# A change to a kernel

A Trainium2 kernel in raw Bass. Each change is traced through the code before it is run; then its result is given, and at the end why.

## The inputs

From the reference program:

~~~python
kernel_name = 'mk_decoder_postln_d1_seqx_r4_81af96'
~~~

The reference program's inputs, by name, type and shape:

~~~text
x: float32 [4, 512, 512]
ctx_2048: float32 [4, 512, 512]
L0_attn_W_K: float32 [16, 128, 512]
L0_attn_W_Q: float32 [16, 128, 512]
L0_attn_W_V: float32 [16, 128, 512]
L0_attn_W_O: float32 [512, 2048]
L0_xattn_gamma: float32 []
L0_ffn_W_g: float32 [2048, 512]
L0_ffn_W_u: float32 [2048, 512]
L0_ffn_W_d: float32 [512, 2048]
~~~

## The kernel

This version passes the check below. Parts that the changes do not touch are left out, as marked.

~~~python
import math
from contextlib import ExitStack
from dataclasses import dataclass
import numpy as np
import concourse.bass as bass
from concourse import mybir
F32 = mybir.dt.float32
F32R = mybir.dt.float32r
BF16 = mybir.dt.bfloat16
ALU = mybir.AluOpType
ACT = mybir.ActivationFunctionType
AX = mybir.AxisListType
P = 128
B, S, D = 4, 512, 512
H, DH = 16, 128
XH, XD = 8, 64
HID = 2048
NT = S // P
# ... lines 19 to 24 left out
LN_EPS = 1e-5
FFN_EPS = 1e-8
ROUND = 1.5 * 2.0 ** 23
def chunk_of(x, c):
    return x.rearrange("p (n c) -> p c n", c=NC)[:, c, :]
class Norm:
    def __init__(self, ctx, nc, name):
        sb = lambda n, shape: ctx.enter_context(nc.sbuf_tensor(f"{name}_{n}", shape, F32))
        self.stats = sb("stats", [P, NT, 6])
        self.mv = sb("mean_var", [P, NT, 2])
        self.var = sb("var_eps", [P, NT])
        self.rstd = sb("rstd", [P, NT])
        sem = lambda n: ctx.enter_context(nc.semaphore(f"{name}_{n}"))
# ... lines 38 to 40 left out
        self.rstd_ready = sem("rstd_ready")
        self.done = sem("done")
# ... lines 43 to 51 left out
    for sem in sems:
        nc.vector.memset(k.unused[:, k.started:k.started + 1], 0.0).then_inc(sem, 1)
        k.started += 1
class Plan:
# ... lines 56 to 60 left out
    def at(self, name, kib, shape, dt=F32):
# ... lines 62 to 69 left out
class ContextRows:
    def __init__(self, ctx, nc, context, gamma):
        sb = lambda n, shape: ctx.enter_context(nc.sbuf_tensor(n, shape, F32))
        sem = lambda n: ctx.enter_context(nc.semaphore(n))
# ... lines 74 to 82 left out
        self.scaled, self.split_hi, self.split_done = sem("ctx_scaled"), sem("ctx_hi"), sem("ctx_split")
# ... lines 84 to 90 left out
    def split(self, nc, pool, halves, k, n):
# ... lines 92 to 95 left out
        nc.gpsimd.tensor_scalar(raw, raw, XSCALE, 1.0, ALU.mult, ALU.mult).then_inc(self.scaled, 1)
        wait_apart(pool, k, self.scaled, n + 1)
        nc.gpsimd.tensor_scalar(halves[:, 0, :], raw, 1.0, 1.0, ALU.mult, ALU.mult).then_inc(self.split_hi, 1)
        wait_apart(pool, k, self.split_hi, n + 1)
        nc.gpsimd.tensor_tensor(halves[:, 1, :], raw, halves[:, 0, :].bitcast(F32), ALU.subtract).then_inc(self.split_done, 1)
# ... lines 101 to 107 left out
    def load_gamma(self, sp):
        sp.dma_start(self.gamma[:], self.gamma_in[None, :].to_broadcast([P, 1])).then_inc(self.gamma_loaded, 16)
class Signs:
    def __init__(self, ctx, nc):
        sem = lambda n: ctx.enter_context(nc.semaphore(n))
# ... lines 113 to 115 left out
    def make_room(self, plan):
        self.gT, self.uT = [plan.at(f"w{n}T", 76 + 16 * i, [P, NC, HID], BF16) for i, n in enumerate("gu")]
# ... lines 118 to 121 left out
def norm_stats(nc, dve, k, norm, tiles, eps, n, first=False):
    if not first:
        wait_apart(dve, k, norm.done, n)
    for t, x in enumerate(tiles):
        last = nc.vector.bn_stats(norm.stats[:, t, :], x)
    last.then_inc(norm.stats_done, 1)
    norm_var(nc, dve, k, norm, eps, n)
def norm_var(nc, dve, k, norm, eps, n):
    wait_apart(dve, k, norm.stats_done, n + 1)
    for t in range(NT):
        last = nc.vector.bn_aggr(norm.mv[:, t, :], norm.stats[:, t, :])
    last.then_inc(norm.aggr_done, 1)
    dve.wait_ge(norm.aggr_done, n + 1)
    nc.vector.tensor_scalar(norm.var[:], norm.mv[:, :, 1], eps, None, ALU.add).then_inc(norm.var_ready, 1)
def norm_apply(nc, dve, norm, tiles, outs, n, each=False):
    dve.wait_ge(norm.rstd_ready, n + 1)
    for t, x in enumerate(tiles):
        last = nc.vector.tensor_scalar(outs[t], x, norm.mv[:, t, 0:1], norm.rstd[:, t:t + 1],
                                       ALU.subtract, ALU.mult)
        if each or t == NT - 1:
            last.then_inc(norm.done, 1)
def stats_tile(nc, dve, norm, x, t, n):
    if t == 0 and n > 0:
        dve.wait_ge(norm.done, n)
    last = nc.vector.bn_stats(norm.stats[:, t, :], x)
    if t == NT - 1:
        last.then_inc(norm.stats_done, 1)
def apply_tile(nc, dve, norm, x, out, t, n):
    if t == 0:
        dve.wait_ge(norm.rstd_ready, n + 1)
    last = nc.vector.tensor_scalar(out, x, norm.mv[:, t, 0:1], norm.rstd[:, t:t + 1], ALU.subtract, ALU.mult)
    if t == NT - 1:
        last.then_inc(norm.done, 1)
def norm_tiles(acc, b):
    return [acc[:, b * NT + t, :] for t in range(NT)]
def norm_gpsimd(nc, pool, norm, minus_half, n):
    pool.wait_ge(norm.var_ready, n + 1)
    nc.gpsimd.tensor_tensor(norm.rstd[:], norm.var[:], minus_half[:], ALU.pow).then_inc(norm.rstd_ready, 1)
def attention(nc, ctx, plan, banks, x_in, wk, wq, wv, wo, wg, wu, wd, acc, signs, rows, k, norm, cross):
    x_v = x_in.rearrange("b (t p) d -> p (b t) d", p=P)
    E, R = 4, 32
# ... lines 163 to 175 left out
    sem = lambda n: ctx.enter_context(nc.semaphore(n))
    halves_of = lambda n, kib, step, shape: [plan.at(f"{n}_{p}", kib + step * i, shape, F32R) for i, p in enumerate(("hi", "lo"))]
    raw = dict(zip(("wk", "wq", "wv", "wo"), rows.nat))
    xT = halves_of("xT", 0, 32, [P, NC, B * S])
    wT = {n: halves_of(f"{n}T", kib, 2, [P, D]) for n, kib in (("wk", 64), ("wq", 68), ("wv", 72), ("wo", 84))}
    w_turned = {n: plan.at(f"{n}_turned", 76 + 2 * i, [P, D]) for i, n in enumerate(raw)}
# ... lines 182 to 184 left out
    probs = plan.at("probs", 100, [P, NPAIR])
    turned = plan.at("turned", 105, [P, E, SLAB])
    placed = [plan.at("placed", 112, [P, E, SLAB]), plan.at("placed_last", 76, [P, E, SLAB])]
    f_turned = plan.at("f_turned", 119, [P, D])
    sign_gu = [plan.at(f"sign_{n}", 121 + i, [P, NC, P], BF16) for i, n in enumerate("gu")]
    sign_d = plan.at("sign_d", 123, [P, D])
    halves = plan.at("ctx_halves", 125, [P, 2, D], F32R)
    pT = [halves_of(f"pT{i}", 129 + 10 * i, 5, [P, E, PCOLS]) for i in range(2)]
    v = [halves_of(f"v{i}", 149 + 4 * i, 2, [P, NT, E, R]) for i in range(2)]
# ... lines 194 to 197 left out
    scratch = [nc.dram_tensor(f"turned_scratch{i}", (P, E, SLAB), F32).ap() for i in range(2)]
# ... lines 199 to 206 left out
    w_hi = {n: sem(f"{n}_hi") for n in raw}
    w_lo = {n: sem(f"{n}_lo") for n in raw}
    f_loaded = {n: sem(f"{n}_loaded") for n in ("wg", "wu", "wd")}
    f_turn, signed, signs_kept = sem("ffn_turned"), sem("ffn_signed"), signs.kept
    xt_full, xt_hi, xt_lo = sem("xt_full"), sem("xt_hi"), sem("xt_lo")
# ... lines 212 to 224 left out
    def load_projection(eng, name, w, h):
        w_h = w[bass.ds(h, 1), :, :].rearrange("o (a s) (e j) -> e s (o a) j", s=R, e=E)
        for e in range(E):
            eng.dma_start(raw[name][e * R:(e + 1) * R, :].rearrange("s (a j) -> s a j", a=E),
                          w_h[e]).then_inc(w_loaded[name], 16)
    def load_output(eng, h):
        for e in range(E):
            eng.dma_start(raw["wo"][e * R:(e + 1) * R, :].rearrange("s (g r) -> s g r", r=R),
                          wo[:, bass.ds(h * DH + e * R, R)].rearrange("(g s) r -> s g r", s=R)).then_inc(w_loaded["wo"], 16)
    def load_gate_up(eng, name, h):
        w, slot = {"wg": (wg, 0), "wu": (wu, 1)}[name]
        w_h = w[bass.ds(h * P, P), :].rearrange("(a s) (e j) -> e s a j", s=R, e=E)
        for e in range(E):
            eng.dma_start(raw_ffn[e * R:(e + 1) * R, slot, :].rearrange("s (a j) -> s a j", a=E),
                          w_h[e]).then_inc(f_loaded[name], 16)
    def load_down(eng, h):
        for e in range(E):
            eng.dma_start(raw_ffn[e * R:(e + 1) * R, 0, :].rearrange("s (g r) -> s g r", r=R),
                          wd[:, bass.ds(h * P + e * R, R)].rearrange("(g s) r -> s g r", s=R)).then_inc(f_loaded["wd"], 16)
    def sync(sp):
        def exchange(i, par, loads=None, landing=0):
# ... lines 246 to 250 left out
            if landing:
                sp.wait_ge(w_lo["wo"], H)
# ... lines 253 to 256 left out
            for c in range(E):
                sp.dma_start(placed[landing][c * R:(c + 1) * R, :, :],
                             scratch[par][:, c, :].rearrange("(a r) x -> r a x", a=E)).then_inc(landed, 16)
# ... lines 260 to 270 left out
        for name, w in (("wk", wk), ("wq", wq), ("wv", wv)):
# ... lines 272 to 283 left out
        def loads(h, b, more):
            if not more:
                for name in {1: ("wk", "wq"), 2: ("wv",), 3: ("wo",)}.get(b, ()) if h < H - 1 else ():
# ... lines 287 to 294 left out
            if b == 1 and more:
                wait_apart(sp, k, w_turn["wq"], h + 2)
                load_projection(sp, "wk", wk, h + 2)
                load_projection(sp, "wq", wq, h + 2)
            if b == 2:
                wait_apart(sp, k, f_turn, h * 3 + 2)
                load_down(sp, h)
# ... lines 302 to 338 left out
    def by_chunk(x):
        return x.rearrange("p (a c s) -> p c a s", a=E, c=NC)
    def weight_views(name, part):
# ... lines 342 to 345 left out
        return by_chunk(tmp), out.rearrange("p (c a s) -> p c a s", c=NC, a=E)
    def gpsimd(pool):
        def weight_lo(name, n):
            pool.wait_ge(w_hi[name], n)
            tmp, out = weight_views(name, 1)
            hi = weight_views(name, 0)[1]
            nc.gpsimd.tensor_tensor(out, tmp, hi.bitcast(F32), ALU.subtract).then_inc(w_lo[name], 1)
        def halves_lo(i, par, landing=0):
            pool.wait_ge(pv_hi, i * 2 + 1)
            nc.gpsimd.tensor_tensor(v[par][1][:], landed_values(landing), v[par][0][:].bitcast(F32), ALU.subtract).then_inc(v_lo, 1)
            pool.wait_ge(pv_hi, i * 2 + 2)
            nc.gpsimd.tensor_tensor(pT[par][1][:], landed_probs(landing), pT[par][0][:].bitcast(F32), ALU.subtract).then_inc(p_lo, 1)
        make_constants(nc, pool, k)
        for name in ("wk", "wq", "wv"):
            weight_lo(name, 1)
        halves_lo(0, 0)
        def step(h, b):
            if b == 0:
                weight_lo("wk", h + 2)
# ... lines 365 to 368 left out
            if b == 0:
                weight_lo("wq", h + 2)
# ... lines 371 to 379 left out
        halves_lo(FIRST + 2, 0, 1)
        norm_gpsimd(nc, pool, norm, k.minus_half, 0)
        halves_lo(FIRST + 3, 1)
        rows.split(nc, pool, halves, k, H - 1)
# ... lines 384 to 393 stand in the diff
                                            start=(n == 1), stop=(n == 3 * NC))
            last.then_inc(full, 1)
        def scores():
            for t in range(NT):
# ... lines 398 to 401 left out
        def values_product(i, b, bank):
# ... lines 403 to 411 left out
            for j in range(NT):
                for vp, pp in SPLIT:
                    n += 1
                    last_mm = nc.tensor.matmul(bank[:, j * P:S].rearrange("p (t a s) -> p t a s", a=E, s=R),
# ... lines 416 to 419 left out
        def output_product(i, second=0):
            pe.wait_ge(z_lo, i + 2)
            for t in range(NT):
                if isinstance(i, int) and i > FIRST:
                    pe.wait_ge(o_added, (i - 1) * NT + (t + 1))
                for n, (zp, wp) in enumerate(SPLIT):
                    last_mm = nc.tensor.matmul(s_bank[t][:], zT[second][zp][:, t * P:(t + 1) * P], wT["wo"][wp][:],
# ... lines 427 to 429 left out
        for name in BEGIN:
            what, n = name[0], int(name[1:])
            if what == "x":
                pe.wait_ge(x_loaded[n], 16)
                if n in (5, 7):
                    pe.wait_ge(xt_lo, (n + 1) // 3)
                elif n > NT and n % 2 == 0:
                    pe.wait_ge(xt_lo, n - 1)
# ... lines 438 to 441 left out
                last.then_inc(xt_full, 1)
            elif what == "s":
                pe.wait_ge(q_lo, n + 1)
                pe.wait_ge(xt_lo, (n + 2) * NT)
# ... lines 446 to 457 stand in the diff
            new = nb == 0
            pe.wait_ge(k_lo, i + AHEAD)
            if new:
                pe.wait_ge(w_lo["wk"], h + 2)
            project("wk", nb, k_bank, k_full)
            values_product(i, b, z_bank)
            pe.wait_ge(q_lo, i + AHEAD)
            if new:
                pe.wait_ge(w_lo["wq"], h + 2)
            project("wq", nb, q_bank, q_full)
            if b == 0:
                pe.wait_ge(w_lo["wo"], h + 1)
# ... lines 470 to 472 left out
            if new:
                pe.wait_ge(w_lo["wv"], h + 2)
            project("wv", nb, v_bank, v_full)
# ... lines 476 to 483 left out
        project("wk", B - 1, k_bank, k_full)
        pe.wait_ge(q_lo, ITEMS - 1)
        project("wq", B - 1, q_bank, q_full)
        pe.wait_ge(v_turn, ITEMS - 1)
        project("wv", B - 1, v_bank, v_full)
# ... lines 489 to 492 left out
        pe.wait_ge(w_lo["wo"], H)
# ... lines 494 to 513 left out
    def scalar(act):
        def hi(out, bank, done):
            nc.scalar.copy(out, bank[:]).then_inc(done, 1)
        def weight_hi(name, n):
            act.wait_ge(w_turn[name], n)
            tmp, out = weight_views(name, 0)
            nc.scalar.copy(out, tmp).then_inc(w_hi[name], 1)
# ... lines 521 to 526 left out
        def halves_hi(i, par, landing=0):
            act.wait_ge(landed, i * (16 * E) + 16 * E)
            nc.scalar.copy(v[par][0][:], landed_values(landing)).then_inc(pv_hi, 1)
            nc.scalar.copy(pT[par][0][:], landed_probs(landing)).then_inc(pv_hi, 1)
        def sign(h, m):
            act.wait_ge(f_turn, h * 3 + (m + 2))
            act.wait_ge(signs_kept, h * 48 + 1)
            if m < 2:
                out, x = sign_gu[m][:].rearrange("p c (a s) -> p c a s", a=E), by_chunk(f_turned[:])
            else:
                out, x = sign_d[:], f_turned[:]
            nc.scalar.activation(out, x, ACT.Sign).then_inc(signed, 1)
        load_projection(act, "wk", wk, 0)
        act.wait_ge(k.cleared, 1)
        nc.scalar.copy(k.unused[:, 15:16], k.ones[:, 0:1])
        load_projection(act, "wq", wq, 0)
# ... lines 543 to 554 stand in the diff
            elif what == "k":
                act.wait_ge(k_full, n + 1)
                hi(kT[0][:], k_bank, k_hi)
            elif what == "q":
                act.wait_ge(q_full, n + 1)
                hi(qT[0][:], q_bank, q_hi)
            elif what == "s" and n < 2:
# ... lines 562 to 564 left out
        def step(h, b):
# ... lines 566 to 569 left out
            if b == 0:
                weight_hi("wk", h + 2)
                weight_hi("wo", h + 1)
            if b == 1:
                weight_hi("wv", h + 2)
# ... lines 575 to 581 left out
            if b == 0:
                weight_hi("wq", h + 2)
# ... lines 584 to 594 left out
        weight_hi("wo", H)
# ... lines 596 to 614 left out
    def vector(dve):
        def lo(parts, bank, hi_done, n, done):
            dve.wait_ge(hi_done, n)
            nc.vector.tensor_tensor(parts[1][:], bank[:], parts[0][:].bitcast(F32), ALU.subtract).then_inc(done, 1)
        def turn_views(out, x, chunked):
            if not chunked:
                return out, x
            return out.rearrange("p (a c s) -> p a c s", a=E, c=NC), x.rearrange("p (a r c) -> p a c r", a=E, c=NC)
        def turn_weight(name, n):
            if not isinstance(n, int) or n > 1:
                dve.wait_ge(w_lo[name], n - 1)
            dve.wait_ge(w_loaded[name], n * (16 * E))
            nc.vector.transpose(*turn_views(w_turned[name][:], raw[name][:], name != "wo")).then_inc(w_turn[name], 1)
        def turn_ffn(name, h, m):
            dve.wait_ge(signed, h * 3 + m + 1)
            dve.wait_ge(f_loaded[name], h * (16 * E) + 16 * E)
            nc.vector.transpose(*turn_views(f_turned[:], raw_ffn[:, m % 2, :], m < 2)).then_inc(f_turn, 1)
        def rows_of_scores(i, par):
            for t in range(NT):
                wait_apart(dve, k, scores_full, i * NT + (t + 1))
                n = (t + 1) * P
                nc.vector.tensor_tensor_reduce(
                    out=probs[:, s_at[t]:s_at[t] + n], in0=s_bank[t][:, 0:n],
                    in1=k.mask[:, S - n:S], scale=-SCALE, scalar=3.0e38, op0=ALU.add, op1=ALU.min,
                    accum_out=low[:, par, t:t + 1]).then_inc(logits_ready, 1)
        def turn_probs(i, par):
            for t, j, n in TURNS:
                dve.wait_ge(exp_done, i * NT + (t + 1))
                at = s_at[t] + j * P
                first = p_at[j] + t - j
                step = p_at[j + 1] - 1 - p_at[j] if n == 2 else 1
                last = nc.vector.transpose(
                    turned[:, :, 0:PCOLS].rearrange("p c (n s) -> p n c s", s=R)[:, first:first + step * (n - 1) + 1:step],
                    probs[:, at:at + n * P].rearrange("p (n c r) -> p n c r", c=E, r=R))
            last.then_inc(p_turn, 1)
        def turn_v(i, par):
            dve.wait_ge(v_full, i + 1)
            if not isinstance(i, int) or i > 0:
                dve.wait_ge(written, i * 16)
            nc.vector.transpose(turned[:, :, PCOLS:SLAB].rearrange("p c (j s) -> p j c s", j=NT),
                                v_bank[:].rearrange("p (j c r) -> p j c r", c=E, r=R)).then_inc(v_turn, 1)
        dve.wait_ge(k.ready, 1)
        start_at_one(nc, k, z_lo, signed, signs_kept, f_turn, rows.split_done)
# ... lines 658 to 667 stand in the diff
                    turn_weight("wo", 1)
                dve.wait_ge(xt_hi, n + 1)
# ... lines 670 to 675 stand in the diff
                if n > 0:
                    turn_probs(n - 1, (n - 1) % 2)
                lo(qT, q_bank, q_hi, n + 1, q_lo)
            elif what == "v":
                turn_v(n, n % 2)
            elif what == "s":
                rows_of_scores(n, n)
        def add_outputs(i, b):
# ... lines 684 to 686 left out
            for t in range(NT):
                dve.wait_ge(o_full, i * NT + (t + 1))
                nc.vector.scalar_tensor_tensor(out=acc[:, b * NT + t, :], in0=s_bank[t][:], scalar=recip[:, b, t:t + 1],
                                               in1=acc[:, b * NT + t, :], op0=ALU.mult, op1=ALU.add).then_inc(o_added, 1)
        def step(h, b):
            i = h * B + b
            if b < 3:
                turn_weight(("wk", "wv", "wo")[b], h + 2)
# ... lines 695 to 697 left out
            if b == 0:
                turn_weight("wq", h + 2)
# ... lines 700 to 725 left out
        norm_stats(nc, dve, k, norm, norm_tiles(acc, 0), LN_EPS, 0, first=True)
# ... lines 727 to 768 left out
def cross_attention(nc, ctx, plan, bank, acc, source, norm1, quant, signs, k):
# ... lines 770 to 772 left out
    ITEMS, UNITS = B * XH, B * XH * NT
    PAIRS = XH // 2
    sb = lambda n, shape, dt=F32: ctx.enter_context(nc.sbuf_tensor(n, shape, dt))
    sem = lambda n: ctx.enter_context(nc.semaphore(n))
    probs = [plan.at(f"xprobs{i}", 8 * i, [P, NT, S]) for i in range(4)]
    val = [plan.at(f"val_{p}", 32 + 16 * i, [P, NT, PAIRS, 4, XD], F32R) for i, p in enumerate(("hi", "lo"))]
    cp = [plan.at(f"cp{i}", 64 + 4 * i, [P, 2, D], F32R) for i in range(2)]
    xs = [plan.at(f"xs{i}", 72 + 2 * i, [P, D], F32R) for i in range(2)]
    pT = [plan.at(f"xpT_{p}", 131 + 8 * i, [P, NT, S], F32R) for i, p in enumerate(("hi", "lo"))]
    z_gamma = plan.at("z_gamma", 147, [P, D])
# ... lines 783 to 786 left out
    z_bank, score_bank, pt_bank = [bank[0], bank[3]], bank[1:3], bank[4:8]
# ... lines 788 to 793 left out
    recip_ready, probs_ready = sem("xrecip_ready"), sem("xprobs_ready")
    pt_full, pt_hi, pt_lo = sem("xpt_full"), sem("xpt_hi"), sem("xpt_lo")
    z_full, z_scaled, z_added = sem("xz_full"), sem("xz_scaled"), sem("xz_added")
    BEGIN_BANKS = (bank[1], bank[2], bank[3], bank[0])
    def bank_of(v):
# ... lines 799 to 810 stand in the diff
        return h % 2 == 1 and exists(b + 1, B)
    def pair_ends(b, h):
        return h % 2 == 1 and exists(b * XH + h, ITEMS - 1)
    def value_bank(b, pair):
        return score_bank[pair % 2] if b < 0 else pt_bank[NT - 1]
    def is_item(b, h, *item):
        return (b, h) == item
    def normalises(b):
        return b + 2 < B
    def tile_of(b, t):
        return acc[:, b * NT + t, :]
    def batches(eng, step):
        for b in range(B):
            for h in range(XH):
# ... lines 825 to 842 left out
    def sync(sp):
        def step(b, h):
            m = b * XH + h
# ... lines 846 to 850 left out
            if is_item(b, h, B - 2, 0):
# ... lines 852 to 862 left out
    def apply_norm(dve, b, t):
        tile = tile_of(b, t)
        nc.vector.tensor_scalar(tile, tile, norm1.mv[:, t, 0:1], norm1.rstd[:, t:t + 1], ALU.subtract, ALU.mult).then_inc(applied, 1)
    def queries_lo(pool, b, pair):
        wait_apart(pool, k, x_hi, b * PAIRS + pair)
        nc.gpsimd.tensor_tensor(x_parts[:, 1, :].bitcast(F32R), tile_of(b, pair), x_parts[:, 0, :], ALU.subtract).then_inc(x_lo, 1)
    def normalise(pool, m, q):
        wait_apart(pool, k, recip_ready, m + 1)
        for t in range(NT):
            nc.gpsimd.tensor_scalar(probs[q][:, t, :], probs[q][:, t, :], recip[:, q, t:t + 1], 1.0,
                                    ALU.mult, ALU.mult).then_inc(probs_ready, 1)
    def begin_gpsimd(pool):
        queries_lo(pool, 0, 1)
        normalise(pool, 0, 0)
        normalise(pool, 1, 1)
# ... lines 878 to 883 stand in the diff
                nb, nh = ahead(b, h, 4)
# ... lines 885 to 894 stand in the diff
                wait_apart(pool, k, z_scaled, b * PAIRS + (h // 2 + 3))
                tile = tile_of(b, h // 2)
                nc.gpsimd.tensor_tensor(tile, z_gamma[:], tile, ALU.add).then_inc(z_added, 1)
# ... lines 898 to 903 stand in the diff
        pe.wait_ge(nat_loaded[pair], b * 16 + 32)
        for j in range(NT):
            last = nc.tensor.transpose(to[:, j * P:(j + 1) * P], nat[pair][:, j * P:(j + 1) * P], k.ident[:])
        last.then_inc(vt_full, 1)
# ... lines 908 to 942 left out
    def tensor(pe):
        def step(b, h):
            m = b * XH + h
# ... lines 946 to 985 left out
    def queries_hi(act, b, pair):
# ... lines 987 to 990 left out
        nc.scalar.copy(x_parts[:, 0, :].bitcast(F32R), tile_of(b, pair)).then_inc(x_hi, 1)
# ... lines 992 to 1007 left out
    def scalar(act):
        def step(b, h):
            m = b * XH + h
# ... lines 1011 to 1028 left out
    def pair_lo(dve, b, pair):
        dve.wait_ge(vt_hi, (b + 1) * PAIRS + (pair + 1))
        nc.vector.tensor_tensor(values_of(val[1], pair), transposed(b, pair), values_of(val[0], pair).bitcast(F32),
                                ALU.subtract).then_inc(vt_lo, 1)
    def values_lo(dve, pair):
        pair_lo(dve, -1, pair)
    def first_queries_lo(dve):
        dve.wait_ge(norm1.rstd_ready, 1)
        tile = acc[:, 0, :]
        nc.vector.tensor_scalar(tile, tile, norm1.mv[:, 0, 0:1], norm1.rstd[:, 0:1], ALU.subtract, ALU.mult).then_inc(first_applied, 1)
        for h in range(2):
# ... lines 1040 to 1042 left out
            nc.vector.scalar_tensor_tensor(out=xs[h][other, :], in0=acc[rows, 0, :], scalar=1.0, in1=xs[h][rows, :].bitcast(F32),
                                           op0=ALU.mult, op1=ALU.subtract).then_inc(first_lo, 1)
# ... lines 1045 to 1049 left out
    def turned_lo(dve, u, jt):
        dve.wait_ge(pt_hi, u + 1)
        nc.vector.tensor_tensor(pT[1][:, jt, :], pt_bank[jt][:], pT[0][:, jt, :].bitcast(F32), ALU.subtract).then_inc(pt_lo, 1)
# ... lines 1053 to 1055 left out
    def norm1_stats(dve, b, t):
        if t == 0:
            wait_apart(dve, k, applied, b * NT - 1)
        last = nc.vector.bn_stats(norm1.stats[:, t, :], tile_of(b, t))
        if t == NT - 1:
            last.then_inc(norm1.stats_done, 1)
    def begin_vector(dve):
        start_at_one(nc, k, z_scaled, z_scaled, z_added)
        for v in range(3, S_AHEAD):
# ... lines 1065 to 1078 left out
            if v == S_AHEAD - 1:
                norm_var(nc, dve, k, norm1, LN_EPS, 1)
        dve.wait_ge(source.gamma_loaded, 16)
    def vector(dve):
        def beside(b, u):
            if normalises(b):
                if u in NORM1_STATS:
# ... lines 1086 to 1121 stand in the diff
                u = m * NT + j
                if exists(u + S_AHEAD, UNITS):
                    tile_max(dve, u + S_AHEAD, (h + (j + S_AHEAD) // NT) % 4, (j + S_AHEAD) % NT)
                if exists(u + PT_AHEAD, UNITS):
                    turned_lo(dve, u + PT_AHEAD, (j + PT_AHEAD) % NT)
                if j == 2 and exists(m + 2, ITEMS):
                    reciprocals(dve, m + 2, (h + 2) % 4)
                if j == 1 and h < NT and exists(b + 1, B):
                    dve.wait_ge(norm1.rstd_ready, b + 2)
# ... lines 1131 to 1137 left out
        nc.vector.scalar_tensor_tensor(out=tile, in0=z_bank[(PAIRS - 1) % 2][:], scalar=source.gamma[:, 0:1], in1=tile,
                                       op0=ALU.mult, op1=ALU.add).then_inc(z_added, 1)
    begin = CrossBegin(cp, begin_sync, clear_values, apply_norm, begin_gpsimd, transpose_values, scores, begin_tensor,
                       values_hi, first_queries_hi, begin_scalar, values_lo, first_queries_lo, row_max, begin_vector)
    end = CrossEnd(exp_done, UNITS, pt_full, z_scaled, z_added, B * PAIRS, lambda h: ((B - 1) * XH + h + 1) * NT)
    return Programs(sync, gpsimd, tensor, scalar, vector), begin, end
class Quantiser:
    E, R = 4, 32
    def __init__(self, ctx, nc, plan, acc, k, norm2, norm_q):
        sb = lambda n, shape, dt=F32: ctx.enter_context(nc.sbuf_tensor(n, shape, dt))
        sem = lambda n: ctx.enter_context(nc.semaphore(n))
        self.nc, self.acc, self.k, self.norm2, self.norm_q = nc, acc, k, norm2, norm_q
        self.xhat = plan.at("xhat", 108, [P, NT, D])
        self.scaled = plan.at("scaled", 116, [P, NT, D])
        self.turned = plan.at("x_turned", 116, [P, self.E, NC, NT, self.R], BF16)
        self.xq = plan.at("xq", 124, [P, NT, D], BF16)
        self.row_step = [plan.at("row_step0", 128, [P, S]), plan.at("row_step1", 64, [P, S])]
        self.xqT = [plan.at(f"xqT{i}", 149 + 4 * i, [P, self.E, NC, P], BF16) for i in range(2)]
        self.amax = sb("amax", [P, NT])
        self.per_unit = sb("steps_per_unit", [P, NT])
        self.steps = [sb(f"quant_steps{i}", [P, self.R]) for i in range(2)]
        self.steps_turned = sb("steps_turned", [P, self.R])
# ... lines 1160 to 1165 stand in the diff
        self.written, self.xqt_landed, self.row_landed = sem("xq_written"), sem("xqt_landed"), sem("row_step_landed")
    def tiles_of(self, b):
        return norm_tiles(self.acc, b)
    def normed(self, b, t):
        return self.acc[:, b * NT + t, :]
    def hat(self, b, t):
        return self.xhat[:, t, :]
    def clear_steps(self, pool):
        for x in self.steps:
            last = self.nc.gpsimd.memset(x[:], 0.0)
        last.then_inc(self.cleared, 1)
    def stats(self, dve, norm, b, t):
        if norm is self.norm_q and t == 0:
            dve.wait_ge(self.norm2.done, b + 1)
# ... lines 1180 to 1187 stand in the diff
            last.then_inc(self.amax_ready, 1)
    def levels(self, dve, b):
        if b == 0:
            dve.wait_ge(self.cleared, 1)
        dve.wait_ge(self.amax_ready, b + 1)
        self.nc.vector.tensor_scalar(self.steps[b % 2][:, 0:NT], self.amax[:], 1.0 / 127.0, None, ALU.mult)
        self.nc.vector.reciprocal(self.per_unit[:], self.amax[:]).then_inc(self.recip_done, 1)
        dve.wait_ge(self.recip_done, b + 1)
        self.nc.vector.tensor_scalar(self.per_unit[:], self.per_unit[:], 127.0, None, ALU.mult).then_inc(self.per_unit_ready, 1)
    def scale_tile(self, dve, b, t):
        if t == 0:
            dve.wait_ge(self.per_unit_ready, b + 1)
            if b > 0:
                dve.wait_ge(self.written, b * 32)
        last = self.nc.vector.tensor_scalar(self.scaled[:, t, :], self.xhat[:, t, :], self.per_unit[:, t:t + 1], ROUND,
                                            ALU.mult, ALU.add)
        if t == NT - 1:
# ... lines 1205 to 1211 stand in the diff
    def turn_steps(self, dve, b):
# ... lines 1213 to 1219 stand in the diff
        if t == NT - 1:
            last.then_inc(self.x_turn, 1)
    def send(self, sp, b):
        sp.wait_ge(self.step_turn, b + 1)
        sp.dma_start(self.step_scratch, self.steps_turned[:]).then_inc(self.written, 16)
        sp.wait_ge(self.x_turn, b + 1)
# ... lines 1226 to 1237 stand in the diff
    E, R = quant.E, quant.R
    TILES = B * NHT
    SETS = 5
    AHEAD_FROM = TILES - 8
    sem = lambda n: ctx.enter_context(nc.semaphore(n))
    wdT = plan.at("wdT_f32r", 0, [P, NHT * D], F32R)
    gate = [plan.at(f"gate{i}", 32 + 2 * i, [P, S]) for i in range(2)]
    silu = [plan.at(f"silu{i}", 36 + 2 * i, [P, S]) for i in range(2)]
    prod = [plan.at(f"prod{i}", 40 + 2 * i, [P, S]) for i in range(2)]
    pT = [[plan.at(f"prod{i}_{p}", 44 + 4 * i + 2 * n, [P, S], F32R) for n, p in enumerate(("hi", "lo"))] for i in range(SETS)]
    g_bank, u_bank, y_bank = bank[0:2], bank[2:4], bank[4:8]
# ... lines 1249 to 1254 left out
    def tokens(x):
        return x.rearrange("p (a t r) -> p a t r", a=E, r=R)
# ... lines 1257 to 1259 left out
            eng.wait_ge(y_full, (b + 1) * NT)
        else:
            eng.wait_ge(down_done, b * (NHT - 1) + t + 1)
    def sync(sp):
        def load_down(q):
# ... lines 1265 to 1275 stand in the diff
                if b > 0:
                    sp.wait_ge(gate_ready, b * NHT)
                quant.land(sp, b + 1)
            if b > 0:
                sp.wait_ge(norm3.done, b)
                sp.dma_start(out_v[:, (b - 1) * NT:b * NT, :], acc[:, (b - 1) * NT:b * NT, :]).then_inc(stored, 16)
        for t in range(NT):
            sp.wait_ge(norm3.done, B + t)
# ... lines 1284 to 1286 left out
    def gpsimd(pool):
        def split_lo(n):
            pool.wait_ge(p_hi, n + 1)
            nc.gpsimd.tensor_tensor(pT[n % SETS][1][:], prod[n % 2][:], pT[n % SETS][0][:].bitcast(F32), ALU.subtract).then_inc(p_lo, 1)
        for n in range(TILES):
            b, t = divmod(n, NHT)
            if b + 1 < B and t == N2_VAR:
                norm_gpsimd(nc, pool, quant.norm2, k.minus_half, b + 1)
            if b + 1 < B and t == NQ_VAR:
                norm_gpsimd(nc, pool, quant.norm_q, k.minus_half, b + 1)
            if b > 0 and t == N3_VAR:
                norm_gpsimd(nc, pool, norm3, k.minus_half, b - 1)
            split_lo(n)
        for t in range(NT):
            pool.wait_ge(norm3.var_ready, B - 1 + t + 1)
            nc.gpsimd.tensor_tensor(norm3.rstd[:, t:t + 1], norm3.var[:, t:t + 1], k.minus_half[:, t:t + 1], ALU.pow).then_inc(norm3.rstd_ready, 1)
            pool.wait_ge(norm3.rstd_ready, B - 1 + t + 1)
            nc.gpsimd.tensor_scalar(shift[:, t:t + 1], norm3.mv[:, t, 0:1], norm3.rstd[:, t:t + 1], -1.0, ALU.mult, ALU.mult).then_inc(shifted, 1)
    def tensor(pe):
        def gate_up(n):
            b, t = divmod(n, NHT)
            if t == 0:
                pe.wait_ge(quant.xqt_landed, (b + 1) * 16 * E)
# ... lines 1310 to 1317 left out
            for w, to in ((gT, g_bank[n % 2]), (uT, u_bank[n % 2])):
                for c in range(NC):
                    last = nc.tensor.matmul(to[:].rearrange("p (a x) -> p a x", a=E), w[:, c, t * P:(t + 1) * P],
# ... lines 1321 to 1358 left out
    def scalar(act):
# ... lines 1360 to 1366 left out
        for t in range(NT):
            x = quant.tiles_of(B - 1)[t]
            act.wait_ge(shifted, t + 1)
            nc.scalar.activation(x, x, ACT.Identity, bias=shift[:, t:t + 1], scale=norm3.rstd[:, t:t + 1]).then_inc(norm3.done, 1)
    def vector(dve):
        def product(n):
# ... lines 1373 to 1375 left out
            nc.vector.tensor_tensor(prod[n % 2][:].rearrange("p (t a r) -> p a t r", a=E, r=R), tokens(u_bank[n % 2][:]),
                                    tokens(silu[n % 2][:]), ALU.mult).then_inc(prod_ready, 1)
        def add_outputs(b):
            tiles = quant.tiles_of(b)
            for t in range(NT):
                dve.wait_ge(y_full, b * NT + t + 1)
                nc.vector.scalar_tensor_tensor(out=tiles[t], in0=y_bank[t][:], scalar=quant.steps[b % 2][:, t:t + 1],
                                               in1=tiles[t], op0=ALU.mult, op1=ALU.add).then_inc(y_added, 1)
        def last_output(t):
            x = quant.tiles_of(B - 1)[t]
            dve.wait_ge(y_full, (B - 1) * NT + t + 1)
            nc.vector.scalar_tensor_tensor(out=x, in0=y_bank[t][:], scalar=quant.steps[(B - 1) % 2][:, t:t + 1],
                                           in1=x, op0=ALU.mult, op1=ALU.add).then_inc(y_added, 1)
            if t == 0:
                dve.wait_ge(norm3.done, B - 1)
            dve.wait_ge(y_added, (B - 1) * NT + t + 1)
            nc.vector.bn_stats(norm3.stats[:, t, :], x).then_inc(norm3.stats_done, 1)
            dve.wait_ge(norm3.stats_done, B - 1 + t + 1)
            nc.vector.bn_aggr(norm3.mv[:, t, :], norm3.stats[:, t, :]).then_inc(norm3.aggr_done, 1)
            dve.wait_ge(norm3.aggr_done, B - 1 + t + 1)
            nc.vector.tensor_scalar(norm3.var[:, t:t + 1], norm3.mv[:, t, 1:2], LN_EPS, None, ALU.add).then_inc(norm3.var_ready, 1)
        def normed_tiles(step, norm, eps, b, t):
            if t == 0:
                for x in range(3):
                    quant.stats(dve, norm, b, x)
            if t == 1:
                quant.stats(dve, norm, b, 3)
                norm_var(nc, dve, k, norm, eps, b)
            if t == 2:
                for x in range(3):
                    quant.apply(dve, norm, step, b, x)
            if t == 3:
                quant.apply(dve, norm, step, b, 3)
        def quantise_beside(b, t):
            normed_tiles(quant.normed, quant.norm2, LN_EPS, b, t)
            normed_tiles(quant.hat, quant.norm_q, FFN_EPS, b, t - 3)
            if t == 6:
                for x in range(2):
                    quant.tile_amax(dve, b, x)
            if t == 7:
                for x in range(2, NT):
                    quant.tile_amax(dve, b, x)
                quant.levels(dve, b)
            if t == 8:
                for x in range(NT):
                    quant.scale_tile(dve, b, x)
                quant.turn_steps(dve, b)
            if t == 9:
                for x in range(NT):
                    quant.round_tile(dve, b, x)
                quant.turn_tile(dve, b, 0)
            if t == 10:
                for x in range(1, NT):
                    quant.turn_tile(dve, b, x)
        def norm3_beside(b, t):
            tiles = quant.tiles_of(b)
            if t == 11:
                dve.wait_ge(y_added, (b + 1) * NT)
                for x in range(3):
                    stats_tile(nc, dve, norm3, tiles[x], x, b)
            if t == 12:
                stats_tile(nc, dve, norm3, tiles[3], 3, b)
                norm_var(nc, dve, k, norm3, LN_EPS, b)
# ... lines 1439 to 1443 left out
        for n in range(TILES):
            b, t = divmod(n, NHT)
            if t == 0:
                dve.wait_ge(quant.row_landed, 16 * (b + 1))
            dve.wait_ge(gu_full, n + 1)
            nc.vector.tensor_tensor(gate[n % 2][:], g_bank[n % 2][:], quant.row_step[b % 2][:], ALU.mult).then_inc(gate_ready, 1)
            if b + 1 < B:
                quantise_beside(b + 1, t)
# ... lines 1452 to 1459 left out
class Constants:
    def __init__(self, ctx, nc):
# ... lines 1462 to 1465 left out
        self.minus_half = sb("minus_half", [P, NT])
# ... lines 1467 to 1471 left out
def make_constants(nc, pool, k):
    for x, value in ((k.ident, 0.0), (k.mask, 0.0), (k.ones, 1.0), (k.minus_half, -0.5)):
# ... lines 1474 to 1481 left out
def decoder_layer(nc, x, context, wk, wq, wv, wo, gamma, wg, wu, wd, out):
    with ExitStack() as ctx:
        acc = ctx.enter_context(nc.sbuf_tensor("acc", [P, B * NT, D], F32))
        k = Constants(ctx, nc)
        norms = [Norm(ctx, nc, n) for n in ("norm1", "norm2", "normq", "norm3")]
# ... lines 1487 to 1490 left out
        quant = Quantiser(ctx, nc, plan, acc, k, norms[1], norms[2])
        bank = [ctx.enter_context(nc.psum_tensor(f"bank{i}", [P, 512], F32)) for i in range(8)]
        cross, begin, end = cross_attention(nc, ctx, plan, bank, acc, rows, norms[0], quant, signs, k)
        self_attention = attention(nc, ctx, plan, bank, x, wk, wq, wv, wo, wg, wu, wd, acc, signs, rows, k, norms[0], begin)
        feed_forward = ffn(nc, ctx, plan, bank, acc, signs, out, quant, k, norms[3], end)
# ... lines 1496 to 1538 left out
~~~

## The check

Each version is built for the chip and then run in the instruction-level simulator with its race detector on. The run must end, and the outputs must be finite and agree with the reference within bounds. A version can fail by a data race, a semaphore race, a deadlock, NaN or inf, wrong values, a read of memory that it has not written, or a refusal by the build. The simulator fills memory that was never written with NaN and refuses most reads of bytes that still belong to an earlier tile. The race detector takes semaphore waits and drains, with what follows from them, as order. Queue order serves between TensorE's matmuls and transposes, except in the row-tile case below; on another engine it does not order a compute instruction's write after an earlier compute instruction's read, whatever the distance. It also counts as data races, when nothing orders them, two engines on one PSUM bank and 32-partition quadrant, reads included; two matmuls from different row tiles of one tiling mode into one bank and quadrant; and two Pool instructions in which different Q7 cores both read or both write the same 16 partitions, the cores being counted from each operand's start partition. A wait on an engine's compute instruction covers its earlier compute instructions. Most reads of SBUF or PSUM bytes last written under another tensor's name are refused, padding included.

## Change 1, to the kernel above

~~~diff
--- before.py
+++ after.py
@@ -384,10 +384,13 @@
         pool.wait_ge(rows.split_done, H + 1)
         cross.begin_gpsimd(pool)
     def tensor(pe):
-        def project(name, b, bank, full):
+        def project(name, b, bank, full, first=False):
             w = wT[name]
             n = 0
             for wp, xp in SPLIT:
+                if first:
+                    pe.wait_ge((w_lo if wp else w_hi)[name], 1)
+                    pe.wait_ge(xt_lo if xp else xt_hi, NT)
                 for c in range(NC):
                     n += 1
                     last = nc.tensor.matmul(bank[:], w[wp][:, c * P:(c + 1) * P], xT[xp][:, c, b * S:(b + 1) * S],
@@ -446,12 +449,10 @@
                 scores()
             else:
                 full, free, bank = {"k": (k_full, k_lo, k_bank), "q": (q_full, q_lo, q_bank), "v": (v_full, v_turn, v_bank)}[what]
-                if n == 0:
-                    pe.wait_ge(w_lo["w" + what], 1)
-                else:
+                if n > 0:
                     pe.wait_ge(free, n)
-                pe.wait_ge(xt_lo, (n + 1) * NT)
-                project("w" + what, n, bank, full)
+                    pe.wait_ge(xt_lo, (n + 1) * NT)
+                project("w" + what, n, bank, full, n == 0)
         def step(h, b):
             i = h * B + b
             nb = (b + AHEAD) % B
@@ -543,12 +544,11 @@
         for name in BEGIN:
             what, n = name[0], int(name[1:])
             if what == "x":
-                if n == 2:
-                    weight_hi("wk", 1)
                 act.wait_ge(xt_full, n + 1)
                 nc.scalar.copy(xT[0][:, :, n * P:(n + 1) * P],
                                X_BANK[n][:].rearrange("p (c n) -> p c n", n=P)).then_inc(xt_hi, 1)
                 if n == 3:
+                    weight_hi("wk", 1)
                     weight_hi("wq", 1)
                 if n == 4:
                     weight_hi("wv", 1)
@@ -658,10 +658,8 @@
         for name in BEGIN:
             what, n = name[0], int(name[1:])
             if what == "x":
-                if n == 1:
+                if n == 2:
                     turn_weight("wk", 1)
-                if n == 3:
-                    turn_weight("wq", 1)
                 if n == 4:
                     turn_weight("wv", 1)
                 if n == 8:
@@ -670,6 +668,8 @@
                 cols = slice(n * P, (n + 1) * P)
                 nc.vector.tensor_tensor(xT[1][:, :, cols], X_BANK[n][:].rearrange("p (c n) -> p c n", n=P),
                                         xT[0][:, :, cols].bitcast(F32), ALU.subtract).then_inc(xt_lo, 1)
+                if n == 3:
+                    turn_weight("wq", 1)
             elif what == "k":
                 lo(kT, k_bank, k_hi, n + 1, k_lo)
             elif what == "q":
@@ -799,12 +799,8 @@
         return BEGIN_BANKS[v % 4] if v < S_AHEAD else score_bank[v % 2]
     def ahead(b, h, d):
         return b + (h + d) // XH, (h + d) % XH
-    QUANT_FROM = B - 2
-    GAP = 2 * NT + 1
-    NQ_AT, AMAX_AT = GAP + NT, 2 * (GAP + NT)
-    LEVELS_AT = AMAX_AT + NT
-    SCALE_AT = LEVELS_AT + 1
-    ROUND_AT, TURN_AT = SCALE_AT + NT, SCALE_AT + 2 * NT
+    QUANT_FROM = XH + 1
+    N2_POW, N2_APPLY, NQ_STATS, NQ_POW, NQ_APPLY, AMAX, ROUNDED, TURN = 1, 2, 4, 7, 8, 10, 14, 16
     def exists(n, limit):
         return 0 <= n < limit
     def values_follow(b, h):
@@ -878,6 +874,17 @@
         norm_gpsimd(nc, pool, norm1, k.minus_half, 1)
         pool.wait_ge(norm1.rstd_ready, 2)
     def gpsimd(pool):
+        def quantise_beside(pool, i):
+            if i == N2_POW:
+                norm_gpsimd(nc, pool, quant.norm2, k.minus_half, 0)
+            if 0 <= i - N2_APPLY < NT:
+                quant.apply_beside(pool, quant.norm2, quant.normed, 0, i - N2_APPLY)
+            if i == NQ_POW:
+                norm_gpsimd(nc, pool, quant.norm_q, k.minus_half, 0)
+            if 0 <= i - NQ_APPLY < NT:
+                quant.apply_beside(pool, quant.norm_q, quant.hat, 1, i - NQ_APPLY)
+            if 0 <= i - ROUNDED < NT:
+                quant.round_beside(pool, i - ROUNDED)
         def step(b, h):
             m = b * XH + h
             if h % 2 == 0 and exists(m + 4, ITEMS):
@@ -885,10 +892,6 @@
                 queries_lo(pool, nb, nh // 2)
             if is_item(b, h, 1, 1):
                 quant.clear_steps(pool)
-            if is_item(b, h, QUANT_FROM, 2):
-                norm_gpsimd(nc, pool, quant.norm2, k.minus_half, 0)
-            if is_item(b, h, QUANT_FROM, 6):
-                norm_gpsimd(nc, pool, quant.norm_q, k.minus_half, 0)
             if exists(m + 2, ITEMS):
                 normalise(pool, m + 2, (h + 2) % 4)
             if pair_ends(b, h):
@@ -898,6 +901,7 @@
             if normalises(b) and h == XH - 1:
                 norm_gpsimd(nc, pool, norm1, k.minus_half, b + 2)
                 pool.wait_ge(norm1.rstd_ready, b + 3)
+            quantise_beside(pool, m - QUANT_FROM)
         batches(pool, step)
     def transpose_pair(pe, b, pair):
         to = value_bank(b, pair)[:]
@@ -1086,36 +1090,31 @@
                     norm1_stats(dve, b + 2, NORM1_STATS.index(u))
                 if u == NORM1_VAR:
                     norm_var(nc, dve, k, norm1, LN_EPS, b + 2)
-                return
-            v = (b - QUANT_FROM) * XH * NT + u
-            if v % NT == 2:
-                return
-            n = v // NT * (NT - 1) + min(v % NT, 2)
-            if n == 0:
+            quantise_beside(dve, b * XH + u // NT - QUANT_FROM, u % NT)
+        def quantise_beside(dve, i, j):
+            if i == 0 and j == 0:
                 dve.wait_ge(z_added, PAIRS + 1)
                 dve.wait_ge(signs.kept, H * 48 + 1)
                 dve.wait_ge(source.halves_kept, H * 16)
-            quantise_beside(dve, n)
-        def quantise_beside(dve, n):
-            for norm, at, eps, stage in ((quant.norm2, 0, LN_EPS, quant.normed), (quant.norm_q, NQ_AT, FFN_EPS, quant.hat)):
-                if 0 <= n - at < NT:
-                    quant.stats(dve, norm, 0, n - at)
-                if n - at == NT:
-                    norm_var(nc, dve, k, norm, eps, 0)
-                if 0 <= n - at - GAP < NT:
-                    quant.apply(dve, norm, stage, 0, n - at - GAP)
-            if 0 <= n - AMAX_AT < NT:
-                quant.tile_amax(dve, 0, n - AMAX_AT)
-            if n == LEVELS_AT:
+            if i == 0:
+                quant.stats(dve, quant.norm2, 0, j)
+            if i == N2_POW and j == 0:
+                norm_var(nc, dve, k, quant.norm2, LN_EPS, 0)
+            if 0 <= i - NQ_STATS < NT and j == 0:
+                quant.wait_beside(dve, quant.norm2.done, 0, i - NQ_STATS)
+                stats_tile(nc, dve, quant.norm_q, tile_of(0, i - NQ_STATS), i - NQ_STATS, 0)
+            if i == NQ_POW and j == 1:
+                norm_var(nc, dve, k, quant.norm_q, FFN_EPS, 0)
+            if 0 <= i - AMAX < NT and j == 0:
+                quant.wait_beside(dve, quant.norm_q.done, 1, i - AMAX)
+                quant.tile_amax(dve, 0, i - AMAX)
+            if i == AMAX + NT - 1 and j == 1:
                 quant.levels(dve, 0)
-            if 0 <= n - SCALE_AT < NT:
-                quant.scale_tile(dve, 0, n - SCALE_AT)
-            if 0 <= n - ROUND_AT < NT:
-                quant.round_tile(dve, 0, n - ROUND_AT)
-            if n == TURN_AT:
+            if 0 <= i - TURN < NT and j == 0:
+                quant.wait_beside(dve, quant.xq_ready, 2, i - TURN)
+                quant.turn_tile(dve, 0, i - TURN)
+            if i == TURN and j == 1:
                 quant.turn_steps(dve, 0)
-            if 0 <= n - TURN_AT < NT:
-                quant.turn_tile(dve, 0, n - TURN_AT)
         def step(b, h):
             m = b * XH + h
             for j in range(NT):
@@ -1160,6 +1159,7 @@
         self.x_scratch = nc.dram_tensor("x_turned_scratch", (P, self.E, NC * NT * self.R), BF16).ap()
         self.step_scratch = nc.dram_tensor("steps_scratch", (P, self.R), F32).ap()
         self.cleared = sem("steps_cleared")
+        self.beside_half, self.beside_done = sem("quant_half_done"), sem("quant_tile_done")
         self.amax_ready, self.recip_done, self.per_unit_ready = sem("amax_ready"), sem("amax_recip_done"), sem("per_unit_ready")
         self.scaled_ready, self.xq_ready = sem("scaled_ready"), sem("xq_ready")
         self.x_turn, self.step_turn = sem("xq_turned"), sem("steps_turn_done")
@@ -1180,8 +1180,29 @@
         stats_tile(self.nc, dve, norm, self.normed(b, t), t, b)
     def apply(self, dve, norm, out, b, t):
         apply_tile(self.nc, dve, norm, self.normed(b, t), out(b, t), t, b)
+    def wait_beside(self, dve, done, stage, t):
+        if t == NT - 1:
+            dve.wait_ge(done, 1)
+        else:
+            dve.wait_ge(self.beside_done, stage * (NT - 1) + t + 1)
+    def apply_beside(self, pool, norm, out, stage, t):
+        x = out(0, t)
+        if t == 0:
+            pool.wait_ge(norm.rstd_ready, 1)
+        self.nc.gpsimd.tensor_scalar(x, self.normed(0, t), norm.mv[:, t, 0:1], 1.0, ALU.subtract, ALU.mult).then_inc(self.beside_half, 1)
+        pool.wait_ge(self.beside_half, stage * NT + t + 1)
+        self.nc.gpsimd.tensor_scalar(x, x, norm.rstd[:, t:t + 1], 1.0, ALU.mult, ALU.mult
+                                     ).then_inc(norm.done if t == NT - 1 else self.beside_done, 1)
+    def round_beside(self, pool, t):
+        if t == 0:
+            pool.wait_ge(self.per_unit_ready, 1)
+        self.nc.gpsimd.tensor_scalar(self.scaled[:, t, :], self.xhat[:, t, :], self.per_unit[:, t:t + 1], ROUND,
+                                     ALU.mult, ALU.add).then_inc(self.beside_half, 1)
+        pool.wait_ge(self.beside_half, 2 * NT + t + 1)
+        self.nc.gpsimd.tensor_scalar(self.xq[:, t, :], self.scaled[:, t, :], ROUND, 127.0, ALU.subtract, ALU.min
+                                     ).then_inc(self.xq_ready if t == NT - 1 else self.beside_done, 1)
     def tile_amax(self, dve, b, t):
-        if t == 0:
+        if t == 0 and b > 0:
             dve.wait_ge(self.norm_q.done, b + 1)
         last = self.nc.vector.tensor_reduce(self.amax[:, t:t + 1], self.xhat[:, t, :], AX.X, ALU.max, apply_absolute_value=True)
         if t == NT - 1:
@@ -1205,7 +1226,7 @@
             last.then_inc(self.scaled_ready, 1)
     def round_tile(self, dve, b, t):
         if t == 0:
-            dve.wait_ge(self.scaled_ready, b + 1)
+            dve.wait_ge(self.scaled_ready, b)
         last = self.nc.vector.tensor_scalar(self.xq[:, t, :], self.scaled[:, t, :], ROUND, 127.0, ALU.subtract, ALU.min)
         if t == NT - 1:
             last.then_inc(self.xq_ready, 1)
@@ -1213,7 +1234,7 @@
         dve.wait_ge(self.per_unit_ready, b + 1)
         self.nc.vector.transpose(self.steps_turned[:], self.steps[b % 2][:]).then_inc(self.step_turn, 1)
     def turn_tile(self, dve, b, t):
-        if t == 0:
+        if t == 0 and b > 0:
             dve.wait_ge(self.xq_ready, b + 1)
         last = self.nc.vector.transpose(self.turned[:, :, :, t, :].rearrange("p g c r -> p c g r"),
                                         self.xq[:, t, :].rearrange("p (g r c) -> p c g r", g=self.E, c=NC))
@@ -1226,12 +1247,12 @@
         sp.dma_start(self.x_scratch, self.turned[:].rearrange("p g c t r -> p g (c t r)")).then_inc(self.written, 16)
         sp.wait_ge(self.written, (b + 1) * 32)
     def land(self, sp, b):
+        sp.dma_start(self.row_step[b % 2][:].rearrange("p (a x) -> p a x", a=self.E),
+                     self.step_scratch.rearrange("(a r) x -> a (r x)", a=self.E)[:, 0:P][None, :, :].to_broadcast([P, self.E, P])
+                     ).then_inc(self.row_landed, 16)
         for g in range(self.E):
             sp.dma_start(self.xqT[b % 2][g * self.R:(g + 1) * self.R, :, :, :].rearrange("r a c x -> r a (c x)"),
                          self.x_scratch[:, g, :].rearrange("(a r) x -> r a x", a=self.E)).then_inc(self.xqt_landed, 16)
-        sp.dma_start(self.row_step[b % 2][:].rearrange("p (a x) -> p a x", a=self.E),
-                     self.step_scratch.rearrange("(a r) x -> a (r x)", a=self.E)[:, 0:P][None, :, :].to_broadcast([P, self.E, P])
-                     ).then_inc(self.row_landed, 16)
 def ffn(nc, ctx, plan, bank, acc, signs, out, quant, k, norm3, end):
     out_v = out.rearrange("b (t p) d -> p (b t) d", p=P)
     gT, uT = signs.gT, signs.uT
@@ -1265,11 +1286,10 @@
             sp.wait_ge(end.pt_full, end.item_turned(NT + q))
             for t in range(4 * q, 4 * q + 4):
                 sp.dma_start(wdT[:, t * D:(t + 1) * D].bitcast(F32), signs.d[:, t * D:(t + 1) * D]).then_inc(wd_loaded[q], 16)
-        for q in range(3):
-            load_down(q)
         quant.send(sp, 0)
         quant.land(sp, 0)
-        load_down(3)
+        for q in range(4):
+            load_down(q)
         for b in range(B):
             if b + 1 < B:
                 quant.send(sp, b + 1)
~~~

### Trace

1. Hunks in order.
 - `project` gains `first`, adding waits on `w_hi`/`w_lo` and `xt_hi`/`xt_lo`. The BEGIN branch for n == 0 loses its `w_lo` and `xt_lo` waits.
 - ACT moves `weight_hi("wk", 1)` to n == 3. DVE moves `turn_weight("wk", 1)` to n == 2 and `wq` to after the low half of x3.
 - `QUANT_FROM` becomes an item number, XH + 1 = 9, with new offsets 1, 2, 4, 7, 8, 10, 14, 16.
 - Pool gets `quantise_beside` (pow, apply, round) at the end of each step, and its two old pow calls go.
 - DVE `beside` loses its `return`, and its stages are rewritten over (i, j).
 - `Quantiser` gains `beside_half`, `beside_done`, `wait_beside`, `apply_beside` and `round_beside`. `tile_amax` and `turn_tile` lose their b = 0 wait, and `round_tile` waits for `b`.
 - `land` and the loads in the ffn `sync` are reordered.

2. Start phase. Do the first projections still wait for their operands? `SPLIT` has three pairs (`stop=(n == 3 * NC)`). Each pair now waits for its own weight half and its own x half at NT = 4, so no operand is read early. Only ACT raises `xt_hi` and `w_hi`. Could DVE and ACT lock? DVE's `turn_weight("wq", 1)` follows the x3 low half, which needs `xt_hi` 4, and ACT issues that copy before `weight_hi("wq", 1)`. DVE's `wk` turn needs only its load. No cycle. The assignment of `k_bank` against `X_BANK` is left out, so whether the dropped `xt_lo` wait also protected a bank cannot be read here. The waits for x5 (2), x6 (5) and x7 (2) suggest five rotating banks, which leaves three for k, q and v.

3. First item of the new schedule: m = 9, i = 0. DVE waits `z_added` >= 5. `start_at_one` lists `z_added` once, and batch 0 adds four pairs, the last on Pool at m = 7, which gives 5. The bn_stats on acc tiles 0 to 3 follow that wait. The Pool stages do not wait on `signs.kept` or `halves_kept` themselves. Does Pool write xhat (108 KiB) or xq (124 KiB) over the old attention buffers unordered? Pool's pow waits `norm2.var_ready`, raised by DVE after those waits, so the order carries over.

4. norm2 on Pool. At i = 1 DVE issues `norm_var` and Pool the pow. Tile t = 0 at i = 2 waits `rstd_ready` 1. The in-place subtract raises `beside_half` to t + 1, and Pool waits for exactly that before the multiply. `beside_done` gets 1, 2, 3, and `norm2.done` gets 1 from t = 3. DVE reads tile t at i = 4 + t after `beside_done` t + 1, or `norm2.done` 1 for the last. The counts agree.

5. norm_q. Statistics end at i = 7, j = 0, and the variance is at i = 7, j = 1. Pool waits `var_ready`, then applies at i = 8 to 11 into xhat. `beside_half` runs 5 to 8, `beside_done` runs 4 to 6, and `norm_q.done` reaches 1. `tile_amax` at i = 10 + t waits 4, 5, 6, then `norm_q.done`. `levels` at i = 13, j = 1 waits `cleared`, which Pool raises at m = 9. These are closed by `wait_beside`.

6. Rounding on Pool at i = 14 to 17 (m = 23 to 26). Per tile, `self.scaled[:, t, :]` is written, then read into `self.xq[:, t, :]` after the `beside_half` wait (9 to 12). The operands are SBUF, the first call with a [P, 1] pointer and an immediate as in `normalise`, the second with two immediates, and no PSUM. `beside_done` becomes 7, 8, 9, and `xq_ready` 1 at t = 3.

7. Turning on DVE at i = 16 to 19, j = 0. It reads xq tile t after `beside_done` 7 + t, so the source is ready. What does it write? `self.turned = plan.at("x_turned", 116, ...)` is [P, 4, 4, 4, 32] in BF16: 2048 elements, 4096 bytes, covering 116 to 120 KiB. And `self.scaled = plan.at("scaled", 116, [P, NT, D])` covers 116 to 124 KiB: tile 0 at 116 to 118, tile 1 at 118 to 120. Turn tile 0 writes 64-byte runs at byte offset ((g * 4 + c) * 4 + 0) * 64. For g = 2 and 3 these lie at 2048 and above, inside scaled tile 1.

8. So the question is whether Pool's accesses to scaled tile 1 (i = 15, m = 24) are ordered before DVE's turn tile 0 (i = 16, m = 25, j = 0). The DVE wait there is `self.beside_done, stage * (NT - 1) + t + 1` = 2 * 3 + 0 + 1 = 7. The seventh increment comes from rounding tile 0 at i = 14. Tile 1's final instruction raises the count to 8, which is not awaited until turn tile 1. The wait therefore covers neither the write nor the read of scaled tile 1.

9. Could another chain order them? DVE would need something that Pool issues after the m = 24 rounding, which is the last call of that Pool step. Pool's m = 25 step has odd h, so no `queries_lo`. Its first work is `normalise(pool, 27, ...)`, which waits `recip_ready`. DVE produces that in `reciprocals(dve, m + 2, ...)` at m = 25, j = 2, after j = 0. Thus no Pool result later than the tile 1 rounding can reach DVE before its turn tile 0. Pool results from m = 24's `normalise` precede the rounding and do not cover it. `z_added` last moves at m = 23, since m = 24 has even h. The pair is unordered on any reading of the hidden lines in between.

10. How was this held before? All scaling and rounding ran on DVE, and `turn_tile` at t == 0 waited `xq_ready` b + 1, raised after all four tiles were read out of scaled. The change removes that wait for b = 0 and replaces it with a per-tile one, although the overlay spans tiles. The Trainium skill describes the engines as parallel instruction streams synchronising only through semaphores, and calls unsynchronised concurrent access to the same memory a hazard. Pool probably finishes earlier in time, but no wait makes it so.

11. Remaining places. In the ffn, `round_tile` waits `scaled_ready` b; as b = 0 no longer raises it, b = 1 meets count 1. `land` only reorders DMAs after `send` has waited `written`. Moving `load_down` later changes order on the SP queue, and each load still waits for its own buffers. Stages end at i = 19 (m = 28), inside 32 items.

12. Weighing. The counts and the start phase close on the printed lines. The turn of tile 0 onto bytes 118 to 120 KiB, still used by Pool's scaled tile 1, does not close. The forecast is a data race between Pool and DVE on the overlay at 116 KiB, whatever the timing. It should be reported before any wrong value or hang.

Verdict before the run: it fails with a data race (chance of passing: 6 in 100).

### Result

The version failed with a data race.

~~~text
RaceCondition: Single-core race (core 0)
WRITE(x_turned_53) without proper synchronization with prior op WRITE(scaled_52) which is Pool instruction #414, but this WRITE is only synchronized with Pool instructions through #408.
Prior Instruction I-1294 :  PL TensorScalarPtr out=[dt.float32@scaled_52_set+512:[[2048, 128], [1, 512]]] in=[dt.float32@xhat_51_set+512:[[2048, 128], [1, 512]], dt.float32@steps_per_unit_set+1:[[4, 128], [1, 1]], 12582912] op0=AluOpType.mult reverse0=False op1=AluOpType.add reverse1=False apply_transpose=False is_tensor_scalar_addr=False is_scalar_tensor_tensor=False is_tensor_tensor_scan=False negate_second_output=False  update:S[quant_half_done]++1
Current Instruction I-7847 : DVE StreamTranspose wait:S[quant_tile_done]>=7 out=[dt.bfloat16@x_turned_53_set:[[2048, 128], [128, 4], [512, 4], [1, 32]]] in=[dt.bfloat16@xq_54_set:[[2048, 128], [1, 4], [4, 128]]] 
~~~

## Trying a fix

Steps 7 to 10 found this. Pool #414, the write of scaled tile 1 (+512), meets DVE's turn of tile 0, whose `quant_tile_done` >= 7 covers Pool only through #408. The turn must wait for 8, raised once tile 1 is read out.

~~~diff
--- before.py
+++ after.py
@@ -1112,5 +1112,5 @@
                 quant.levels(dve, 0)
             if 0 <= i - TURN < NT and j == 0:
-                quant.wait_beside(dve, quant.xq_ready, 2, i - TURN)
+                quant.wait_beside(dve, quant.xq_ready, 2, max(i - TURN, 1))
                 quant.turn_tile(dve, 0, i - TURN)
             if i == TURN and j == 1:
~~~

Turn tile 0 now waits for `beside_done` 2 * 3 + 1 + 1 = 8, after Pool's last use of scaled tiles 0 and 1, all that `x_turned` overlays. Tiles 1, 2 and 3 keep 8, 9 and `xq_ready`. Pool raises 8 at m = 24, before DVE's m = 25, and its printed waits there need nothing from that turn. Left-out waits could still close a cycle, and the changed feed-forward loads could show a second fault; both look unlikely. Chance of passing: 87 in 100.

The patched version passed the check.

The pass confirms that waiting for 8 orders the turn of tile 0 after Pool's last use of `scaled` tiles 0 and 1, and that no left-out wait closes a cycle in this check; the patched version was not run on a chip. It cures the fault and keeps the per-tile schedule. The price is that DVE holds that turn, and what it issues after it, until Pool has rounded tile 1. The printed code shows no other place to mend.

## Why change 1 failed

Rule: an engine's write over bytes that another engine used before must be ordered after that engine's last such access, by semaphore waits or drains and what follows from them, whatever names the bytes bear. It comes from the check. Before the change, scaling, rounding and turning all ran on DVE, and the turn of tile 0 waited for `xq_ready`, raised only after all four tiles had been rounded.

On a chip, DVE could overwrite tile 1 before it is rounded, or Pool could overwrite the turned data; that depends on timing and is not run.

The trace in hindsight. Steps 7 to 9 decided it: the shared start, the wait that is one count short, and no later Pool result reaching DVE first. One detail of step 7 is wrong: `beside_done` 7 + t holds for tiles 0 to 2 only, and tile 3 waits for `xq_ready` 1 instead; its conclusion that the source is ready stands.

Step 2's "five rotating banks" is a guess from the printed waits, since the assignment is left out; step 11's "each load still waits for its own buffers" also leans on lines partly left out. The patched version keeps both pieces of code and passes, so this check finds no fault in either; it does not confirm the guessed number of banks.

To carry over. When a wait for a whole stage is split into per-tile waits across engines, check the destination as well as the source: if it overlays another buffer with a different tile layout, one tile's write can touch bytes of tiles not yet awaited.
